# A change to a kernel

A Trainium2 kernel in raw Bass. Each change is traced through the code before it is run; then its result is given, and at the end why.

## The inputs

From the reference program:

~~~python
kernel_name = 'mk_seq_postln_d2_jaxref_r8_00c114'
~~~

The reference program's inputs, by name, type and shape:

~~~text
L0_attn_x: float32 [2, 1024, 256]
L0_attn_in_proj_w: float32 [1160, 256]
L0_attn_conv_w: float32 [640, 4]
L0_attn_conv_b: float32 [640]
L0_attn_dt_bias: float32 [8]
L0_attn_A_log: float32 [8]
L0_attn_D: float32 [8]
L0_attn_norm_w: float32 [512]
L0_attn_out_proj_w: float32 [256, 512]
L0_ffn_w1: float32 [704, 256]
L0_ffn_w2: float32 [704, 256]
L0_ffn_w3: float32 [256, 704]
L1_attn_W_qkv: float32 [256, 8192]
L1_attn_W_z: float32 [256, 4096]
L1_attn_W_b: float32 [256, 32]
L1_attn_W_a: float32 [256, 32]
L1_attn_conv_weight: float32 [8192, 4]
L1_attn_dt_bias: float32 [32]
L1_attn_A_log: float32 [32]
L1_attn_norm_w: float32 [128]
L1_attn_W_out: float32 [4096, 256]
L1_ffn_gate_w: float32 [704, 256]
L1_ffn_up_w: float32 [704, 256]
L1_ffn_down_w: float32 [256, 704]
L1_ffn_gate_s: float32 [704]
L1_ffn_up_s: float32 [704]
L1_ffn_down_s: float32 [256]
~~~

## The kernel

This version passes the check below. Parts that the changes do not touch are left out, as marked.

~~~python
from contextlib import ExitStack, contextmanager
import numpy as np
import concourse.bass as bass
from concourse import mybir
F32 = mybir.dt.float32
BF16 = mybir.dt.bfloat16
F32R = mybir.dt.float32r
I32 = mybir.dt.int32
ALU = mybir.AluOpType
ACT = mybir.ActivationFunctionType
AX = mybir.AxisListType.X
P = 128
B, L, D = 2, 1024, 256
KT = D // P
N = B * L
W = 512
C = 128
NC = L // C
# ... lines 19 to 21 left out
DI, DS, MH, HD = 512, 64, 8, 64
# ... lines 23 to 25 left out
HK, HV = 16, 32
HEADS = HK
R = HV // HK
U = NC * R
# ... lines 30 to 91 left out
def layernorm(nc, k, banks, r, x, part):
    G = r.shape[2] // W
    with ExitStack() as ctx:
# ... lines 95 to 99 left out
        with stage(nc, "mean_ready", "centred", "squared", "var_ready", "std_ready", "inv_ready",
# ... lines 101 to 122 left out
            def _(act):
                for g in range(G):
# ... lines 125 to 131 left out
                    act.activation(std[:, g % 2, :], banks[2 + g % 2][:, :], ACT.Sqrt,
                                   bias=k.eps5[:, :]).then_inc(std_ready, 1)
# ... lines 134 to 151 left out
def ffn(nc, k, banks, x, r, part, w_up, w_gate, w_down, ternary, scales=None):
    G = N // W
    with ExitStack() as ctx:
# ... lines 155 to 192 left out
        if ternary:
            size = sb("ffn_size", [P, 3])
            half = sb("ffn_half", [P, 2, 3])
# ... lines 196 to 333 left out
def projected_conv(nc, pairs, raw, steps, plain=()):
    S, T = len(steps), len(steps) + len(plain)
    with stage(nc, "product", "evacuated", "tapped", "ready", "chained") as (
# ... lines 337 to 349 left out
        def _(act):
# ... lines 351 to 354 left out
            for s, (w, cols, taps, bias, out) in enumerate(steps):
# ... lines 356 to 363 left out
                else:
                    act.activation(out, src, ACT.Identity, scale=taps[:, TAPS - 1:TAPS],
                                   bias=bias).then_inc(evacuated, 1)
# ... lines 367 to 376 left out
        def _(dve):
            n = 0
            for s, (w, cols, taps, bias, out) in enumerate(steps):
                m = w.shape[2]
                dve.wait_ge(evacuated, s + 1)
                for j in range(TAPS - 1):
                    if j:
                        dve.wait_ge(chained, n)
                    ins = dve.scalar_tensor_tensor(out=out, in0=raw[0:m, s % 2, j:j + L],
# ... lines 386 to 393 left out
def mamba_scalars(nc, k, banks, t, x):
    both = lambda ap: ap.rearrange("p (c b h) -> p c b h", b=B, h=MH)
    bias = t.per_head[:, 0, :].unsqueeze(1).unsqueeze(1).to_broadcast([P, NC, B, MH])
# ... lines 397 to 588 left out
def mamba(nc, k, banks, pairs, x, r, a):
    with ExitStack() as ctx:
        sb = lambda n, s: ctx.enter_context(nc.sbuf_tensor(n, s, F32))
        w = sb("m_w", [P, KT, MIN])
        wo = sb("m_wo", [P, DI // P, D])
# ... lines 594 to 601 left out
        S = sb("m_S", [DS, B, DI])
# ... lines 603 to 676 left out
S32 = 32
NB32 = C // S32
units = lambda m: m.rearrange("p c r l -> p (c r) l")
# ... lines 680 to 682 left out
def delta_scalars(nc, k, banks, t, a, x, b):
# ... lines 684 to 686 left out
    with stage(nc, "projected", "moved", "softened", "log_ready", "sums_ready", "rows_ready", "beta_exp",
# ... lines 688 to 706 left out
        def _(dve):
# ... lines 708 to 719 left out
            dve.tensor_scalar(t.beta[:, :, :], t.beta[:, :, :], 1.0, None, ALU.add).then_inc(step, 1)
# ... lines 721 to 726 left out
            for m in range(2):
                ins = dve.tensor_copy(t.rows[:, 0, m, :], banks[4 + m][:, 0:C])
            ins.then_inc(rows_moved, 1)
# ... lines 730 to 732 left out
        def _(act):
            act.wait_ge(moved, 1)
            act.activation(t.beta[:, :, :], t.beta[:, :, :], ACT.Exp, scale=-1.0).then_inc(beta_exp, 1)
            act.activation(t.u[:, 1, :, :], t.u[:, 0, :, :], ACT.Abs).then_inc(softened, 1)
            act.wait_ge(softened, 1)
            act.activation(t.u[:, 1, :, :], t.u[:, 1, :, :], ACT.Exp, scale=-1.0).then_inc(softened, 1)
            act.wait_ge(softened, 2)
            act.activation(t.u[:, 1, :, :], t.u[:, 1, :, :], ACT.Ln, bias=k.ones[:, 0:1]).then_inc(softened, 1)
            act.wait_ge(step, 4)
            for j, f in enumerate((NUPTO, AFTER, ALL)):
                act.activation(field(f), by_head(banks[1 + j][:, 0:NC * HV].rearrange("p (c h) -> p c h", h=HV)),
                               ACT.Exp).then_inc(softened, 1)
            act.wait_ge(rows_moved, 1)
            for m in range(2):
                ins = act.activation(t.rows[:, 1, m, :], banks[4 + m][:, 0:C], ACT.Exp)
            ins.then_inc(rows_moved, 1)
        @block.sync
        def _(sp):
            sp.wait_ge(rows_moved, 2)
            for f in range(2):
                for m in range(2):
                    sp.dma_start(a.rows[f, b, 4 * m:4 * m + 4, :, :].rearrange("c h l -> (c h) l"),
                                 t.rows[:, f, m, :]).then_inc(rows_stored, 16)
            sp.wait_ge(rows_stored, 64)
SEMAPHORES = (
    "keys_seen", "rest_ready", "news", "decayed", "news_moved", "state_add", "state_ready", "outs", "gated",
# ... lines 759 to 765 stand in the diff
class Step:
    def __init__(self, before, b, h, scan=False, follow=False, conv=False, past=False, load_wo=False, load_w=False):
        self.before, self.b, self.h, self.o = before, b, h, 1 - b
        self.hn = h if b == 0 else (h + 1 if h is not None else None)
        self.hc = h + 1 if h is not None else None
        self.scan, self.follow, self.conv, self.past = scan, follow, conv, past
        self.load_wo, self.load_w = load_wo, load_w
        names = []
        for c in range(NC):
            if scan:
# ... lines 776 to 778 left out
                    names.append(f"z{c + 1}")
            names += {0: ["nk", "nq"] if follow else [],
                      1: ["vt0", "vt1"] if follow else [],
                      2: (["vt2", "vt3"] if follow else []) + (["pyt0", "pyt1"] if past else []),
# ... lines 783 to 790 stand in the diff
        self.first = 1 if past else 0
        self.first_guess = 1 if follow or past else 0
        self.z = before.after if before else dict.fromkeys(SEMAPHORES, 0)
        here = dict.fromkeys(SEMAPHORES, 0)
        if scan:
            here.update(keys_seen=NC - 1, rest_ready=NC - 1, news=NC, decayed=NC - 1, news_moved=NC,
                        state_add=NC - 1, state_ready=NC - 1, outs=NC, gated=NC)
# ... lines 798 to 804 stand in the diff
        halves = int(past) + int(scan)
        sets = int(scan) + int(follow or past)
        here.update(y_squared=halves, y_summed=halves, var_ready=halves, y_normed=halves, guessed=sets,
                    newton=12 * sets, wo_in=16 if load_wo else 0, w_in=32 if load_w else 0)
        self.after = {n: self.z[n] + here[n] for n in SEMAPHORES}
def steps(nc, k, banks, t, a, x, *todo):
# ... lines 811 to 813 left out
    pair = lambda bank: bank[:, 0:R * P]
    flat = lambda m: m.rearrange("p r l -> p (r l)")
    wide = k.psum[:, 0:2, :].rearrange("p j l -> p (j l)")
    key, qe, V, K, PT, TT, mine, sc = ((lambda m: (lambda p: m[:, p]))(m) for m in (
        t.key, t.qe, t.V, t.K, t.PT, t.TT, t.mine, t.sc))
# ... lines 819 to 821 left out
    def since(eng, sem, n):
        if n > 0:
            eng.wait_ge(sem, n)
    with stage(nc, "spare_ready", "free6", "free7", *SEMAPHORES) as (
            block, spare_ready, free6, free7,
            keys_seen, rest_ready, news, decayed, news_moved, state_add, state_ready, outs, gated,
# ... lines 828 to 834 stand in the diff
        def _(sp):
            for it in plan:
                b, h, o, hn, hc, at, z, before = it.b, it.h, it.o, it.hn, it.hc, it.at, it.z, it.before
                scan, follow, conv, past = it.scan, it.follow, it.conv, it.past
                first, first_guess, load_wo, load_w = it.first, it.first_guess, it.load_wo, it.load_w
                spare = lambda n: banks[6 + at[n] % 2]
                given = lambda n: free[at[n] % 2]
                moved = lambda eng, n: eng.wait_ge(given(n), at[n] // 2 + 1)
                if follow:
                    since(sp, outs, z["outs"])
                    sp.dma_start(qe(o).rearrange("p c r l -> p c (r l)"),
                                 a.rows[1, o, :, bass.ds(R * hn, R), :].rearrange("c r l -> c (r l)").partition_broadcast(P)
                                 ).then_inc(decay_in, 16)
                    sp.dma_start(t.inv[:, :], a.seed).then_inc(seed_in, 16)
                    for q in range(NB32):
                        rows = slice(q * S32, (q + 1) * S32)
                        if q == 0:
                            sp.wait_ge(E_ready, z["E_ready"] + NC)
                        sp.dma_start(a.blocks[q].rearrange("u j i -> j u i"),
                                     units(t.E[:, :, :, :])[rows, :, rows]).then_inc(blocks_out, 16)
                    sp.wait_ge(blocks_out, z["blocks_out"] + 16 * NB32)
                    sp.wait_ge(spare_ready, at["nq"] + 1)
# ... lines 857 to 859 left out
                if load_wo:
                    if past:
                        sp.wait_ge(spare_ready, at["po1"] + 1)
                    sp.dma_start(t.wo[:, :, :], row(a.w_out, h).rearrange("o p k f -> p (o k) f")).then_inc(wo_in, 16)
                if conv:
                    if follow:
                        sp.wait_ge(PT_ready, z["PT_ready"] + 2)
# ... lines 867 to 869 left out
                if follow:
                    sp.wait_ge(solve_step, z["solve_step"] + STEPS)
                    for e in range(2):
                        sp.dma_start(a.solved.rearrange("q u (t e) i -> e (q u) t i", e=2)[e],
                                     t.inv[64 * e:64 * e + 64, :].rearrange("p (t i) -> p t i", i=S32)).then_inc(back_out, 16)
                    sp.wait_ge(back_out, z["back_out"] + 32)
                    for q in range(NB32):
                        rows = slice(q * S32, (q + 1) * S32)
                        sp.dma_start(t.TTc[rows, :, :], a.solved[q].rearrange("u k i -> k u i")).then_inc(back_in, 16)
                    for q in range(NB32):
                        rows = slice(q * S32, (q + 1) * S32)
# ... lines 881 to 896 left out
        def _(pool):
            for it in plan:
                b, h, o, hn, hc, at, z, before = it.b, it.h, it.o, it.hn, it.hc, it.at, it.z, it.before
                scan, follow, conv, past = it.scan, it.follow, it.conv, it.past
                first, first_guess, load_wo, load_w = it.first, it.first_guess, it.load_wo, it.load_w
                spare = lambda n: banks[6 + at[n] % 2]
                given = lambda n: free[at[n] % 2]
                moved = lambda eng, n: eng.wait_ge(given(n), at[n] // 2 + 1)
# ... lines 905 to 939 left out
                if follow:
# ... lines 941 to 943 left out
                    for r in range(R):
                        ins = pool.tensor_tensor(qe(o)[:, :, r, :], qe(o)[:, :, r, :], q, ALU.mult)
# ... lines 946 to 972 left out
        def _(pe):
            count = 0
            for it in plan:
                b, h, o, hn, hc, at, z, before = it.b, it.h, it.o, it.hn, it.hc, it.at, it.z, it.before
                scan, follow, conv, past = it.scan, it.follow, it.conv, it.past
                first, first_guess, load_wo, load_w = it.first, it.first_guess, it.load_wo, it.load_w
                spare = lambda n: banks[6 + at[n] % 2]
                given = lambda n: free[at[n] % 2]
                moved = lambda eng, n: eng.wait_ge(given(n), at[n] // 2 + 1)
                def take(name):
                    nonlocal count
                    assert at[name] == count, (name, names, count)
                    if count >= 2:
                        pe.wait_ge(free[count % 2], count // 2)
                    count += 1
                    return spare(name)
# ... lines 989 to 997 left out
                def gate(c):
# ... lines 999 to 1002 left out
                    mm.then_inc(spare_ready, 1)
# ... lines 1004 to 1011 left out
                def turn(name, parts):
# ... lines 1013 to 1015 left out
                    mm.then_inc(spare_ready, 1)
                def turn_y(name, half, i):
                    turn(name, [t.y[:, half, 2 * i + c, r * P:(r + 1) * P] for r in range(R) for c in range(2)])
                def project(name, i):
                    out = take(name)
                    for r in range(R):
                        mm = pe.matmul(out[:, :], t.wo[:, r, i * P:(i + 1) * P], t.yT[:, r, :], start=r == 0, stop=r == R - 1)
                    mm.then_inc(spare_ready, 1)
                for c in range(NC):
                    p = c % 2
                    if c == 0:
                        since(pe, w_in, z["w_in"])
                    if scan and c == 0:
                        gate(0)
                    if conv and c == 0:
                        piece(0, 0)
                        piece(0, 1)
                    if scan and c:
                        pe.wait_ge(state_ready, z["state_ready"] + c)
# ... lines 1035 to 1040 stand in the diff
                    if follow and c == 2:
                        pe.wait_ge(E_ready, z["E_ready"] + NC)
                        pe.wait_ge(silu_done, z["silu_done"] + 2)
                        gram(0, t.cq[:, :])
                    if follow and c == 3:
                        pe.wait_ge(PT_ready, z["PT_ready"] + 1)
                        gram(1, t.cq[:, :])
# ... lines 1048 to 1056 stand in the diff
                            pe.wait_ge(rest_ready, z["rest_ready"] + c)
                        rest = V(b)[:, 0, :] if c == 0 else t.rest[:, :]
                        for r in range(R):
                            mm = pe.matmul(banks[3][:, r * P:(r + 1) * P], TT(b)[:, c * R + r, :], rest[:, r * P:(r + 1) * P],
                                           start=True, stop=True)
                        mm.then_inc(news, 1)
                        if c:
                            pe.wait_ge(gated, z["gated"] + c)
# ... lines 1065 to 1070 stand in the diff
                        gram(0, key(o))
                    if conv and c and c % 2 == 0:
                        piece(c // 2, 2)
                        piece(c // 2, 3)
                    if scan and c < NC - 1:
                        pe.wait_ge(decayed, z["decayed"] + c + 1)
                        pe.matmul(pair(banks[2]), K(b)[:, c, :], t.Und[:, p, :], start=True, stop=True).then_inc(state_add, 1)
                    if scan:
                        if c == 0:
                            since(pe, gated, z["gated"])
                        pe.wait_ge(news_moved, z["news_moved"] + c + 1)
# ... lines 1082 to 1089 left out
                    if follow and c == 0:
                        out = take("nk")
                        pe.wait_ge(squared, z["squared"] + 1)
                        norm(out, t.E[:, 0:4, :, :].rearrange("p c r l -> p (c r l)")).then_inc(spare_ready, 1)
                    if conv and c == 0:
                        piece(0, 3)
                    if follow and c == 0:
                        out = take("nq")
                        pe.wait_ge(squared, z["squared"] + 2)
                        norm(out, t.blk[:, :]).then_inc(spare_ready, 1)
# ... lines 1100 to 1107 left out
                    if past and c == 3:
                        moved(pe, "pyt0")
                        moved(pe, "pyt1")
                        for i in range(KT):
                            project(f"po{i}", i)
                    if follow and c == 4:
                        for i in range(2):
                            turn(f"kt{i}", [cut(key(o), 4 * i + j) for j in range(4)])
                    if scan and c == 6:
                        pe.wait_ge(y_normed, z["y_normed"] + first + 1)
                        for i in range(2):
                            turn_y(f"yt{i}", 0, i)
# ... lines 1120 to 1166 stand in the diff
                b, h, o, hn, hc, at, z, before = it.b, it.h, it.o, it.hn, it.hc, it.at, it.z, it.before
                scan, follow, conv, past = it.scan, it.follow, it.conv, it.past
                first, first_guess, load_wo, load_w = it.first, it.first_guess, it.load_wo, it.load_w
                spare = lambda n: banks[6 + at[n] % 2]
                given = lambda n: free[at[n] % 2]
                moved = lambda eng, n: eng.wait_ge(given(n), at[n] // 2 + 1)
                def silu(i, dst, src):
                    act.activation(dst, src, ACT.Silu).then_inc(silu_done, 1)
                def square_y(n, half):
                    act.activation(t.yq[:, :], t.y[:, half, :, :].rearrange("p c u -> p (c u)"), ACT.Square).then_inc(y_squared, 1)
                def move_yT(name, i):
                    act.wait_ge(spare_ready, at[name] + 1)
                    act.activation(t.yT[:, :, 2 * i * C:2 * (i + 1) * C], spare(name).rearrange("p (r l) -> p r l", r=R),
                                   ACT.Copy, scale=t.nw[:, 0:1]).then_inc(given(name), 1)
                def gate(c):
                    act.wait_ge(spare_ready, at[f"z{c}"] + 1)
                    since(act, gated, z["gated"] + c - 1)
                    act.activation(t.z[:, c % 2, :], pair(spare(f"z{c}")), ACT.Silu).then_inc(given(f"z{c}"), 1)
                for c in range(NC):
                    p = c % 2
                    if follow and c == 0:
                        since(act, keys_seen, z["keys_seen"])
                        since(act, tapped, z["tapped"] - 3)
                        silu(0, key(o), t.ck[:, :])
                    if scan:
                        act.wait_ge(news, z["news"] + c + 1)
                        since(act, outs, z["outs"] + c - 1)
                    if scan and c < NC - 1:
                        for r in range(R):
                            ins = act.activation(t.Und[:, p, r * P:(r + 1) * P], banks[3][:, r * P:(r + 1) * P], ACT.Copy,
                                                 scale=sc(b)[:, 2, c, r:r + 1])
                        ins.then_inc(decayed, 1)
                    if scan:
# ... lines 1200 to 1205 stand in the diff
                    if scan and c == 0:
                        gate(0)
                    if follow and c == 0:
                        since(act, tapped, z["tapped"])
                        silu(1, t.cq[:, :], t.cq[:, :])
                        act.wait_ge(silu_done, z["silu_done"] + 2)
                        act.activation(t.blk[:, :], t.cq[:, :], ACT.Square).then_inc(squared, 1)
                    if past and c == 0:
                        since(act, gated, z["gated"])
                        square_y(0, 1)
                    if scan and c < NC - 1:
# ... lines 1217 to 1220 left out
                    if conv and c % 2 == 0:
# ... lines 1222 to 1225 left out
                        if follow:
                            if s == 1:
                                act.wait_ge(spare_ready, at["vt3"] + 1)
# ... lines 1229 to 1237 left out
                    if follow and c == 4:
                        for i in range(2):
                            act.wait_ge(spare_ready, at[f"kt{i}"] + 1)
                            act.activation(K(o)[:, 4 * i:4 * i + 4, :].rearrange("p c a -> p (c a)"), spare(f"kt{i}")[:, :],
                                           ACT.Copy).then_inc(given(f"kt{i}"), 1)
                    if scan and c == 4:
                        act.wait_ge(gated, z["gated"] + 4)
                        if past:
                            act.wait_ge(spare_ready, at["po1"] + 1)
                        square_y(first, 0)
                    if scan and c == 6:
                        act.wait_ge(y_summed, z["y_summed"] + first + 1)
                        for i in range(2):
# ... lines 1251 to 1276 stand in the diff
                b, h, o, hn, hc, at, z, before = it.b, it.h, it.o, it.hn, it.hc, it.at, it.z, it.before
                scan, follow, conv, past = it.scan, it.follow, it.conv, it.past
                first, first_guess, load_wo, load_w = it.first, it.first_guess, it.load_wo, it.load_w
                spare = lambda n: banks[6 + at[n] % 2]
                given = lambda n: free[at[n] % 2]
                moved = lambda eng, n: eng.wait_ge(given(n), at[n] // 2 + 1)
                def tap(s, j):
# ... lines 1284 to 1288 left out
                    dve.scalar_tensor_tensor(out=out[:, j:], in0=wide[:, 0:L - j], scalar=t.taps[:, s, TAPS - 1 - j:TAPS - j],
                                             in1=out[:, j:], op0=ALU.mult, op1=ALU.add).then_inc(
                                                 tapped if j == TAPS - 1 else chained, 1)
                def weigh(half, f, out, ready):
                    dve.wait_ge(grams, z["grams"] + (1 if f else 3) + half)
                    for c in range(4 * half, 4 * half + 4):
                        for r in range(R):
                            ins = dve.scalar_tensor_tensor(out=out[:, c, r, :], in0=cut(banks[5], c % 4),
                                                           scalar=t.sc[:, o, f, c, r:r + 1], in1=t.G[:, c, r, :],
                                                           op0=ALU.mult, op1=ALU.mult)
                        if f:
                            ins.then_inc(ready, 1)
                    if not f:
                        ins.then_inc(ready, 1)
                def guess(out, m):
                    return dve.tensor_scalar(out.bitcast(I32), m.bitcast(I32), -0.5, MAGIC, ALU.mult, ALU.add)
                def rms(n, var):
                    dve.wait_ge(y_squared, z["y_squared"] + n)
                    dve.tensor_reduce(t.ss[:, :], t.yq[:, :].rearrange("p (g u) -> p g u", u=P), AX, ALU.add).then_inc(y_summed, 1)
                    dve.wait_ge(y_summed, z["y_summed"] + n)
                    dve.tensor_scalar(var, t.ss[:, :], 1.0 / P, 1e-6, ALU.mult, ALU.add).then_inc(var_ready, 1)
                def move_v(m):
                    dve.wait_ge(spare_ready, at[f"vt{m}"] + 1)
                    for i in range(2):
                        c = 2 * m + i
                        ins = dve.tensor_scalar(V(o)[:, c, :], spare(f"vt{m}")[:, i * R * P:(i + 1) * R * P],
                                                t.root[:, c:c + 1], None, ALU.mult)
                    ins.then_inc(given(f"vt{m}"), 1)
                def add(name, i, at_col):
                    dve.wait_ge(spare_ready, at[name] + 1)
                    cols = t.acc[:, i, at_col:at_col + W]
                    dve.tensor_tensor(cols, cols, spare(name)[:, :], ALU.add).then_inc(given(name), 1)
                for c in range(NC):
                    p = c % 2
                    if scan and c:
                        dve.wait_ge(keys_seen, z["keys_seen"] + c)
                        dve.wait_ge(news, z["news"] + c)
                        for r in range(R):
                            ins = dve.scalar_tensor_tensor(out=t.rest[:, r * P:(r + 1) * P], in0=banks[2][:, r * P:(r + 1) * P],
# ... lines 1328 to 1333 stand in the diff
                        weigh(0, 0, PT(o), PT_ready)
                    if conv and c % 2:
                        tap(c // 2, 1)
                    if scan:
# ... lines 1338 to 1341 left out
                        elif c < NC - 1:
                            for r in range(R):
                                ins = dve.scalar_tensor_tensor(out=t.S[:, r, :], in0=t.S[:, r, :],
                                                               scalar=t.mine[:, b, ALL, c, r:r + 1],
                                                               in1=banks[2][:, r * P:(r + 1) * P], op0=ALU.mult, op1=ALU.add)
                            ins.then_inc(state_ready, 1)
                        dve.wait_ge(outs, z["outs"] + c + 1)
                        moved(dve, f"z{c}")
                        if past and c == 4:
                            dve.wait_ge(spare_ready, at["pyt1"] + 1)
# ... lines 1352 to 1356 left out
                    if follow and c == 0:
                        dve.wait_ge(spare_ready, at["nk"] + 1)
                        dve.wait_ge(mine_ready, z["mine_ready"] + 1)
                        dve.tensor_scalar(t.sums[:, 0, :], spare("nk")[:, 0:NC], 1e-6, None, ALU.add).then_inc(given("nk"), 1)
# ... lines 1361 to 1373 left out
                    if follow and c == 0:
                        dve.wait_ge(spare_ready, at["nq"] + 1)
                        dve.tensor_scalar(t.sums[:, 1, :], spare("nq")[:, 0:NC], 1e-6, float(P), ALU.add, ALU.mult
                                          ).then_inc(given("nq"), 1)
# ... lines 1378 to 1380 left out
                    if (follow or past) and c == 0:
                        guess(t.roots[:, :, :], t.sums[:, :, :]).then_inc(guessed, 1)
# ... lines 1383 to 1385 left out
                    if follow and c == 1:
                        dve.wait_ge(roots, z["roots"] + 1)
                        move_v(0)
                        move_v(1)
                    if follow and c == 3:
                        weigh(1, 0, PT(o), PT_ready)
                    if past and c == 3:
                        for i in range(KT):
                            add(f"po{i}", i, o * L + W)
                    if scan and c == 5:
                        rms(first + 1, t.var[:, :])
                        dve.wait_ge(var_ready, z["var_ready"] + first + 1)
                        guess(t.rstd[:, :], t.var[:, :]).then_inc(guessed, 1)
                    if follow and c == 6:
                        dve.wait_ge(back_in, z["back_in"] + 16 * 2 * NB32)
                        for q, at_col in ((0, 0), (1, S32), (2, 0)):
# ... lines 1402 to 1425 stand in the diff
        sb = lambda n, s: ctx.enter_context(nc.sbuf_tensor("d_" + n, s, F32))
        t.acc = sb("acc", [P, KT, N])
        t.tab = sb("tab", [P, B, HK, FIELDS, NC, R])
        t.taps_all = sb("taps_all", [P, HK, 4, TAPS])
        t.nw = sb("nw", [P, 1])
        t.w, t.wz, t.wo = sb("w", [P, KT, 4 * P]), sb("wz", [P, KT, R * P]), sb("wo", [P, R, D])
        t.far = sb("far", [P, P])
        with ExitStack() as early:
# ... lines 1434 to 1437 left out
            t.rows = sb2("rows", [P, 2, 2, C])
            t.eye = sb2("eye", [P, 2, S32 // 2, S32])
            with stage(nc, "loaded", "decayed", "zeroed", "eye_drawn", "eye_stored") as (
                    block, loaded, decayed, zeroed, eye_drawn, eye_stored):
                @block.sync
                def _(sp):
# ... lines 1444 to 1449 left out
                    for e in range(2):
                        half = slice(64 * e, 64 * e + 64)
                        sp.dma_start(a.seed[half], t.eye[half, e, :, :].rearrange("p t i -> p (t i)")).then_inc(eye_stored, 16)
# ... lines 1453 to 1455 left out
                def _(act):
                    act.wait_ge(loaded, 80)
                    act.activation(t.nega[:, :], t.heads[:, 1, :], ACT.Exp).then_inc(decayed, 1)
# ... lines 1459 to 1477 left out
        t.taps, t.ngc = sb("taps", [P, 4, TAPS]), sb("ngc", [P, NC, R])
        t.mine, t.sc = sb("mine", [P, B, FIELDS, NC, R]), sb("sc", [P, B, 3, NC, R])
        t.ik, t.root, t.iq = sb("ik", [P, NC]), sb("root", [P, NC]), sb("iq", [P, B, NC])
        t.sums, t.roots, t.spare = (sb(n, [P, 3, NC]) for n in ("sums", "roots", "spare"))
# ... lines 1482 to 1485 left out
        t.V, t.TT = sb("V", [P, B, NC, R * P]), sb("TT", [P, B, U, C])
        t.G, t.E = sb("G", [P, NC, R, C]), sb("E", [P, NC, R, C])
        t.Tc, t.TTc = sb("Tc", [P, U, 64]), sb("TTc", [P, U, S32])
        t.blk, t.inv, t.prod = sb("blk", [P, S32 * S32]), sb("inv", [P, S32 * S32 // 2]), sb("prod", [P, S32 * S32 // 2])
        t.X64, t.X32 = t.blk[:, :].rearrange("p (u i) -> p u i", i=64), t.prod[:, :].rearrange("p (u i) -> p u i", i=S32)
        t.y, t.yq = sb("y", [P, 2, NC // 2, R * P]), sb("yq", [P, NC // 2 * R * P])
        t.yT = t.yq[:, :].rearrange("p (r l) -> p r l", r=R)
        t.z, t.rest = sb("z", [P, 2, R * P]), sb("rest", [P, R * P])
        t.Un, t.Und, t.S = sb("Un", [P, 2, R * P]), sb("Und", [P, 2, R * P]), sb("S", [P, R, P])
# ... lines 1495 to 1517 left out
        k.upto, k.after, k.later_block = sb("upto", [P, P]), sb("after", [P, P]), sb("later_block", [P, P])
# ... lines 1519 to 1524 left out
        banks = [k.psum[:, i, :] for i in range(8)]
# ... lines 1526 to 1552 left out
def layout(i):
    t = lambda m: np.ascontiguousarray(np.asarray(m).T)
    g = {n: np.asarray(v) for n, v in i.items()}
    rows = lambda *v: np.ascontiguousarray(np.broadcast_to(np.stack(v), (P, len(v), len(v[0]))))
# ... lines 1557 to 1583 left out
def build(nc, arrays, parts="mfdg"):
# ... lines 1585 to 1594 left out
    a.rows = nc.dram_tensor("rows", (2, B, NC, HV, C), F32, kind="Internal").ap()
# ... lines 1596 to 1608 left out
~~~

## The check

Each version is built for the chip and then run in the instruction-level simulator with its race detector on. The run must end, and the outputs must be finite and agree with the reference within bounds. A version can fail by a data race, a semaphore race, a deadlock, NaN or inf, wrong values, a read of memory that it has not written, or a refusal by the build. The simulator fills memory that was never written with NaN and refuses most reads of bytes that still belong to an earlier tile.

## Change 1, to the kernel above

~~~diff
--- before.py
+++ after.py
@@ -759,7 +759,7 @@
     "silu_done", "squared", "scales", "grams", "E_ready", "PT_ready",
     "mine_ready", "taps_ready", "ngc_ready", "rows_in", "decay_in", "qe_ready", "masked", "G_ready",
     "product", "started", "chained", "tapped", "blocks_out", "blocks_in", "seed_in", "solve_step",
-    "back_out", "back_in", "turned", "y_moved",
+    "back_out", "back_in", "turned", "joined", "x_moved", "y_moved", "t_moved",
     "y_squared", "y_summed", "var_ready", "guessed", "roots", "newton", "y_normed", "wo_in", "w_in")
 STEPS = 2 * (S32 - 1)
 BODY = 3
@@ -783,8 +783,7 @@
                       3: ["po0", "po1"] if past else [],
                       4: ["kt0", "kt1"] if follow else [],
                       6: (["yt0", "yt1"] if scan else []) + (["x32"] if follow else []),
-                      7: (["y32"] if follow else []) + (["o0", "o1"] if scan else [])
-                      + (["x64a", "x64b", "t64a", "t64b"] if follow else [])}.get(c, [])
+                      7: (["y32"] if follow else []) + (["o0", "o1"] if scan else [])}.get(c, [])
         base = before.uses if before else 0
         self.at = {n: base + i for i, n in enumerate(names)}
         self.uses = base + len(names)
@@ -798,7 +797,7 @@
         if follow:
             here.update(silu_done=4, squared=2, scales=2, grams=4, E_ready=NC, PT_ready=2,
                         mine_ready=1, decay_in=16, qe_ready=1, blocks_out=16 * NB32, blocks_in=32, seed_in=16,
-                        solve_step=STEPS, back_out=32, back_in=32 * NB32, turned=1, y_moved=1, roots=1)
+                        solve_step=STEPS, back_out=32, back_in=32 * NB32, turned=1, joined=4, x_moved=3, y_moved=1, t_moved=3, roots=1)
         if conv:
             here.update(taps_ready=1, ngc_ready=1, rows_in=16, masked=2, G_ready=2, product=4, started=4,
                         chained=8, tapped=4)
@@ -828,7 +827,7 @@
             silu_done, squared, scales, grams, E_ready, PT_ready,
             mine_ready, taps_ready, ngc_ready, rows_in, decay_in, qe_ready, masked, G_ready,
             product, started, chained, tapped, blocks_out, blocks_in, seed_in, solve_step,
-            back_out, back_in, turned, y_moved,
+            back_out, back_in, turned, joined, x_moved, y_moved, t_moved,
             y_squared, y_summed, var_ready, guessed, roots, newton, y_normed, wo_in, w_in):
         free = (free6, free7)
         @block.sync
@@ -1035,6 +1034,16 @@
                         if c > 1:
                             pe.wait_ge(rest_ready, z["rest_ready"] + c - 1)
                         pe.matmul(pair(banks[2]), cut(key(b), c), flat(t.S[:, :, :]), start=True, stop=True).then_inc(keys_seen, 1)
+                    if follow and c == 7:
+                        out = take("y32")
+                        pe.wait_ge(x_moved, z["x_moved"] + 1)
+                        moved(pe, "x32")
+                        for u in range(U):
+                            to = slice(u * S32, (u + 1) * S32)
+                            pe.matmul(banks[5][32:64, to], t.TTc[32:64, u, :], t.X32[32:64, u, :], start=True, stop=True)
+                            pe.matmul(out[64:96, to], t.X32[96:128, u, :], t.TTc[96:128, u, :], start=True, stop=True)
+                            mm = pe.matmul(banks[5][0:32, to], t.X32[32:64, u, :], t.TTc[32:64, u, :], start=True, stop=True)
+                        mm.then_inc(spare_ready, 1)
                     if follow and c == 1:
                         pe.wait_ge(E_ready, z["E_ready"] + NC // 2)
                         gram(1, key(o))
@@ -1048,9 +1057,8 @@
                     if conv and c and c % 2 == 0:
                         piece(c // 2, 0)
                         piece(c // 2, 1)
-                    if scan and c == 0:
-                        since(pe, free6, (it.before.uses + 1) // 2 if before else 0)
-                        since(pe, free7, it.before.uses // 2 if before else 0)
+                    if c == 0:
+                        since(pe, t_moved, z["t_moved"])
                     if scan:
                         since(pe, news_moved, z["news_moved"] + c)
                         if c:
@@ -1065,6 +1073,11 @@
                             for r in range(R):
                                 pe.matmul(banks[4][:, r * P:(r + 1) * P], qe(b)[:, c, r, :], t.S[:, r, :],
                                           start=r == 0, stop=False)
+                    if scan and c == 7:
+                        moved(pe, "yt0")
+                        moved(pe, "yt1")
+                        since(pe, wo_in, z["wo_in"] + (16 if load_wo else 0))
+                        project("o0", 0)
                     if follow and c == 0:
                         since(pe, PT_ready, z["PT_ready"])
                         pe.wait_ge(silu_done, z["silu_done"] + 1)
@@ -1120,47 +1133,48 @@
                     if follow and c == 6:
                         out = take("x32")
                         pe.wait_ge(turned, z["turned"] + 1)
-                        for g in (0, 2):
-                            lo, hi = slice(g * S32, (g + 1) * S32), slice((g + 1) * S32, (g + 2) * S32)
-                            for u in range(U):
-                                mm = pe.matmul(out[hi, u * S32:(u + 1) * S32], units(t.E[:, :, :, :])[lo, u, hi],
-                                               t.Tc[lo, u, 0:S32], start=True, stop=True)
+                        since(pe, PT_ready, z["PT_ready"] + 2)
+                        for u in range(U):
+                            to = slice(u * S32, (u + 1) * S32)
+                            pe.matmul(banks[5][32:64, to], units(t.E[:, :, :, :])[0:32, u, 32:64], t.Tc[0:32, u, 0:S32],
+                                      start=True, stop=True)
+                            mm = pe.matmul(out[96:128, to], units(t.E[:, :, :, :])[64:96, u, 96:128], t.Tc[64:96, u, 0:S32],
+                                           start=True, stop=True)
                         mm.then_inc(spare_ready, 1)
                     if follow and c == 7:
-                        out = take("y32")
-                        moved(pe, "x32")
-                        for g in (0, 2):
-                            lo, hi = slice(g * S32, (g + 1) * S32), slice((g + 1) * S32, (g + 2) * S32)
-                            for u in range(U):
-                                if g == 0:
-                                    pe.matmul(out[hi, u * S32:(u + 1) * S32], t.TTc[hi, u, :], t.X32[hi, u, :],
-                                              start=True, stop=True)
-                                mm = pe.matmul(out[lo, u * S32:(u + 1) * S32], t.X32[hi, u, :], t.TTc[hi, u, :],
-                                               start=True, stop=True)
-                        mm.then_inc(spare_ready, 1)
+                        lo, hi = slice(0, 64), slice(64, 128)
+                        def x64(bank, u):
+                            return pe.matmul(bank[hi, u % 8 * 64:(u % 8 + 1) * 64], units(t.E[:, :, :, :])[lo, u, hi],
+                                             t.Tc[lo, u, :], start=True, stop=True)
+                        def t64(bank, u):
+                            return pe.matmul(bank[lo, u % 8 * 64:(u % 8 + 1) * 64], t.X64[hi, u, :], TT(o)[hi, u, hi],
+                                             start=True, stop=True)
+                        pe.wait_ge(y_moved, z["y_moved"] + 1)
+                        pe.wait_ge(t_moved, z["t_moved"] + 1)
+                        for u in range(8):
+                            mm = x64(banks[5], u)
+                        mm.then_inc(joined, 1)
                     if scan and c == 7:
-                        moved(pe, "yt0")
-                        moved(pe, "yt1")
-                        since(pe, wo_in, z["wo_in"] + (16 if load_wo else 0))
-                        for i in range(KT):
-                            project(f"o{i}", i)
+                        out = take("o1")
+                        pe.matmul(out[:, :], t.wo[:, 0, P:2 * P], t.yT[:, 0, :], start=True, stop=False)
                     if follow and c == 7:
-                        lo, hi = slice(0, 64), slice(64, 128)
-                        pe.wait_ge(y_moved, z["y_moved"] + 1)
-                        for i, name in enumerate(("x64a", "x64b")):
-                            out = take(name)
-                            for u in range(8):
-                                mm = pe.matmul(out[hi, u * 64:(u + 1) * 64], units(t.E[:, :, :, :])[lo, 8 * i + u, hi],
-                                               t.Tc[lo, 8 * i + u, :], start=True, stop=True)
-                            mm.then_inc(spare_ready, 1)
+                        pe.wait_ge(x_moved, z["x_moved"] + 2)
                         moved(pe, "y32")
-                        for i, name in enumerate(("t64a", "t64b")):
-                            out = take(name)
-                            moved(pe, ("x64a", "x64b")[i])
-                            for u in range(8):
-                                mm = pe.matmul(out[lo, u * 64:(u + 1) * 64], t.X64[hi, 8 * i + u, :],
-                                               TT(o)[hi, 8 * i + u, hi], start=True, stop=True)
-                            mm.then_inc(spare_ready, 1)
+                        if scan:
+                            pe.wait_ge(news_moved, z["news_moved"] + NC)
+                        for u in range(8):
+                            mx = x64(banks[3], 8 + u)
+                            if u == 7:
+                                mx.then_inc(joined, 1)
+                            mt = t64(banks[5], u)
+                        mt.then_inc(joined, 1)
+                    if scan and c == 7:
+                        pe.matmul(out[:, :], t.wo[:, 1, P:2 * P], t.yT[:, 1, :], start=False, stop=True).then_inc(spare_ready, 1)
+                    if follow and c == 7:
+                        pe.wait_ge(x_moved, z["x_moved"] + 3)
+                        for u in range(8):
+                            mm = t64(banks[3], 8 + u)
+                        mm.then_inc(joined, 1)
         @block.scalar
         def _(act):
             for it in plan:
@@ -1200,6 +1214,7 @@
                         act.activation(t.Un[:, p, :], pair(banks[3]), ACT.Copy).then_inc(news_moved, 1)
                     if c == 0:
                         since(act, spare_ready, before.uses if before else 0)
+                        since(act, joined, z["joined"])
                     if follow and c == 0:
                         act.wait_ge(silu_done, z["silu_done"] + 1)
                         act.activation(t.E[:, 0:4, :, :].rearrange("p c r l -> p (c r l)"), key(o), ACT.Square).then_inc(squared, 1)
@@ -1251,26 +1266,31 @@
                             move_yT(f"yt{i}", i)
                     if follow and c == 6:
                         act.wait_ge(spare_ready, at["x32"] + 1)
-                        for g in (1, 3):
-                            rows = slice(g * S32, (g + 1) * S32)
-                            ins = act.activation(t.X32[rows, :, :], spare("x32")[rows, :].rearrange("p (u i) -> p u i", i=S32),
-                                                 ACT.Copy)
-                        ins.then_inc(given("x32"), 1)
+                        for rows, bank in ((slice(32, 64), banks[5]), (slice(96, 128), spare("x32"))):
+                            act.activation(t.X32[rows, :, :], bank[rows, :].rearrange("p (u i) -> p u i", i=S32),
+                                           ACT.Copy).then_inc(x_moved if rows.start == 32 else given("x32"), 1)
+                    def exps(first_unit, end):
+                        for u in range(first_unit, end):
+                            g = units(t.G[:, :, :, :])[:, u, :]
+                            ins = act.activation(g, g, ACT.Exp, bias=t.ngc[:, u // R, u % R:u % R + 1])
+                        return ins
+                    def move_x64(n, bank):
+                        act.wait_ge(joined, z["joined"] + n + 1)
+                        act.activation(t.X64[64:128, 8 * n:8 * n + 8, :], bank[64:128, :].rearrange("p (u i) -> p u i", i=64),
+                                       ACT.Copy).then_inc(x_moved, 1)
                     if conv and c == 7:
                         act.wait_ge(ngc_ready, z["ngc_ready"] + 1)
+                        act.wait_ge(masked, z["masked"] + 1)
+                        exps(0, U // 2).then_inc(G_ready, 1)
                         act.wait_ge(masked, z["masked"] + 2)
-                    for half in range(2):
-                        if conv and c == 7:
-                            for u in range(U // 2 * half, U // 2 * (half + 1)):
-                                g = units(t.G[:, :, :, :])[:, u, :]
-                                ins = act.activation(g, g, ACT.Exp, bias=t.ngc[:, u // R, u % R:u % R + 1])
-                            ins.then_inc(G_ready, 1)
-                        if follow and c == 7 and half == 0:
-                            for i, name in enumerate(("x64a", "x64b")):
-                                act.wait_ge(spare_ready, at[name] + 1)
-                                act.activation(t.X64[64:128, 8 * i:8 * i + 8, :],
-                                               spare(name)[64:128, :].rearrange("p (u i) -> p u i", i=64),
-                                               ACT.Copy).then_inc(given(name), 1)
+                    if follow and c == 7:
+                        move_x64(0, banks[5])
+                    if conv and c == 7:
+                        exps(U // 2, U // 2 + 3)
+                    if follow and c == 7:
+                        move_x64(1, banks[3])
+                    if conv and c == 7:
+                        exps(U // 2 + 3, U).then_inc(G_ready, 1)
         @block.vector
         def _(dve):
             for it in plan:
@@ -1328,6 +1348,12 @@
                                                            scalar=t.mine[:, b, NUPTO, c, r:r + 1],
                                                            in1=V(b)[:, c, r * P:(r + 1) * P], op0=ALU.mult, op1=ALU.add)
                         ins.then_inc(rest_ready, 1)
+                    if follow and c == 7:
+                        dve.wait_ge(spare_ready, at["y32"] + 1)
+                        grid, grid5 = (m.rearrange("p (u i) -> p u i", i=S32) for m in (spare("y32"), banks[5]))
+                        dve.tensor_copy(t.Tc[32:64, :, 0:S32], grid5[32:64]).then_inc(y_moved, 1)
+                        dve.tensor_copy(TT(o)[0:32, :, 32:64], grid5[0:32]).then_inc(t_moved, 1)
+                        dve.tensor_copy(TT(o)[64:96, :, 96:128], grid[64:96]).then_inc(given("y32"), 1)
                     if follow and c == 1:
                         weigh(1, 1, t.E, E_ready)
                     if follow and c == 2:
@@ -1402,24 +1428,22 @@
                             rows = slice(q * S32, (q + 1) * S32)
                             ins = dve.transpose(t.Tc[rows, :, at_col:at_col + S32], t.TTc[rows, :, :])
                         ins.then_inc(turned, 1)
-                    if follow and c == 7:
-                        dve.wait_ge(spare_ready, at["y32"] + 1)
-                        grid = spare("y32").rearrange("p (u i) -> p u i", i=S32)
-                        dve.tensor_copy(t.Tc[32:64, :, 0:S32], grid[32:64]).then_inc(y_moved, 1)
-                        dve.tensor_copy(TT(o)[0:32, :, 32:64], grid[0:32])
-                        dve.tensor_copy(TT(o)[64:96, :, 96:128], grid[64:96]).then_inc(given("y32"), 1)
                     if conv and c == 7:
                         tap(3, 2)
                     if scan and c == 7:
-                        for i in range(KT):
-                            add(f"o{i}", i, b * L)
+                        add("o0", 0, b * L)
                     if conv and c == 7:
                         tap(3, 3)
+                    def move_t64(i, bank):
+                        dve.wait_ge(joined, z["joined"] + i + 3)
+                        dve.tensor_copy(TT(o)[0:64, 8 * i:8 * i + 8, 64:128],
+                                        bank[0:64, :].rearrange("p (u i) -> p u i", i=64)).then_inc(t_moved, 1)
                     if follow and c == 7:
-                        for i, name in enumerate(("t64a", "t64b")):
-                            dve.wait_ge(spare_ready, at[name] + 1)
-                            dve.tensor_copy(TT(o)[0:64, 8 * i:8 * i + 8, 64:128],
-                                            spare(name)[0:64, :].rearrange("p (u i) -> p u i", i=64)).then_inc(given(name), 1)
+                        move_t64(0, banks[5])
+                    if scan and c == 7:
+                        add("o1", 1, b * L)
+                    if follow and c == 7:
+                        move_t64(1, banks[3])
 def delta(nc, k, banks, x, a):
     t = Names()
     with ExitStack() as ctx:
~~~

### Trace

1. Hunks in order.
- `SEMAPHORES` gains `joined`, `x_moved`, `t_moved`.
- Spare-bank uses `x64a/b`, `t64a/b` leave slot 7.
- Follow counts become `joined=4, x_moved=3, y_moved=1, t_moved=3`.
- The stage unpack gets the same names.
- PE: the y32 work moves to just after the `keys_seen` matmul of c=7, using `banks[5]` and the spare.
- PE, c=0: the free6/free7 waits become a `t_moved` wait.
- PE: `o0` moves up, after the first part of outs.
- PE: x32 now splits between `banks[5]` and the spare; x64/t64 use `banks[5]` and `banks[3]`; `o1` is split around them.
- Act: a `joined` wait at c=0; the x32 move is split; exps and x64 moves are interleaved, with the first half of G after `masked` 1.
- DVE: y32 copies move up; `o0`, t64, `o1`, t64 follow.

2. Names and counts. Tuple and unpack both read `back_out, back_in, turned, joined, x_moved, y_moved, t_moved`, so they align. `joined`: x64 on bank 5 gives 1, `mx` at u=7 gives 2, `mt` gives 3, the last t64 gives 4. `x_moved`: x32 rows 32:64 give 1, two `move_x64` give 3. `t_moved`: the copy to `TT[0:32]` gives 1, two `move_t64` give 3. Each semaphore is raised by one engine only. All agree with `here`.

3. Spare order. With scan and follow, slot 6 is z7, yt0, yt1, x32 and slot 7 is y32, o0, o1. PE takes y32 at the top of c=7, o0 after the news matmul, o1 later: the same order, so the `at[name] == count` assertion holds and `spare_ready` rises in that order. y32 reuses yt1's bank, o0 reuses x32's, o1 reuses y32's; `take` waits for the earlier release each time. Without scan only y32 remains in slot 7.

4. Is `banks[5]` free at x32? Its printed readers in this step ahead of x32 are `weigh` for E and PT. PE waits `PT_ready, z + 2`, which follows the second PT weigh, the fourth gram. E_ready at NC was already awaited at c=2. The bank is free.

5. x32 values and rows. u=0 and u=15 write columns 0:32 and 480:512, exactly one 512-column bank. The bank 5 matmul reads partitions 0:32 and writes 32:64; the spare one reads 64:96 and writes 96:128. Two row tiles, but two banks, so the row-tile collision does not arise. The increment is on the last matmul; the Trainium skill (TensorE) states that matmuls complete in program order, so Act's read of bank 5 is covered. Act then raises `x_moved` for rows 32:64 and x32's release for rows 96:128.

6. y32. PE waits both before it reads X32[32:64] and X32[96:128]. The bank 5 outputs 32:64 and 0:32 both come from row tile 32, the spare output 64:96 from row tile 96. Bank 5 [32:64] is overwritten only after `x_moved` 1, meaning Act has read it. The three products are those of the old loop: TTcᵀX for g=0, XᵀTTc for g=0 and g=2. DVE reads after `spare_ready`, from matching partitions, into Tc[32:64], TT[0:32] and TT[64:96]. The matmul still outstanding reads none of those.

7. x64 on bank 5. PE waits `y_moved` 1 and `t_moved` 1. That gives Tc[32:64, 0:32] its data and means DVE has read both parts of bank 5. Then 8 matmuls of 64 columns from rows 0:64 write partitions 64:128. Act's `move_x64(0)` waits `joined` 1. The earlier row-tile-32 writes to this bank finished before DVE copied them.

8. Interleaved loop. `mx` writes bank 3 [64:128] from rows 0:64; `mt` writes bank 5 [0:64] from rows 64:128. Could bank 3 still be under Act's read of the last news? `pe.wait_ge(news_moved, z["news_moved"] + NC)` closes that for `Un`; the `Und` reads end at c=6, earlier on Act. Bank 5: `x_moved` 2 means Act has finished reading, so the row tile changes only after the earlier writes landed. t64 needs X64 units 0..7 (`x_moved` 2) and TT[64:96, 96:128] (`moved(pe, "y32")`, raised on that very copy). Act reads bank 3 after `joined` 2, when all eight `mx` are done and PE writes only bank 5 or the o1 spare.

9. The last t64 writes bank 3 [0:64] after `x_moved` 3, so Act has left bank 3 and units 8..15 of X64 exist. DVE reads bank 5 at `joined` 3 and bank 3 at `joined` 4. Bank 3 then has no concurrent user.

10. The o1 group. `start=True, stop=False` opens it in the spare; the x64/t64 starts between touch banks 3 and 5 only, and a start clears bits only in its own bank and quadrants. The second matmul accumulates correctly. o0 runs while the `banks[4]` group is open, again a different bank. yT and wo waits stand before o0 and so precede o1 too.

11. Deadlock at c=7. PE's y32 needs only Act's c=6 work, which needs x32, which needs `turned` from DVE's c=6. DVE does rest(7), which needs `keys_seen` 7 (issued before y32) and news 7; then y32. PE's news 8 follows, Act moves it, PE finishes outs, then x64. Act: masked 1, exps, masked 2, `joined` 1, `joined` 2. DVE: o0, taps, `joined` 3, o1, `joined` 4. PE's order is joined 1, o1 first half, joined 2 and 3, o1 second half, joined 4. Each wait has its producer ahead, with no cycle on the printed lines.

12. Removed waits at the next c=0. `since(pe, t_moved, z["t_moved"])` comes before the news matmul on bank 3 and before `gram(0, ...)` on bank 5, and covers TT(b) and DVE's reads of both banks. The TT[64:96] copy was awaited by `moved(pe, "y32")`. K and V moves were released on spares that later `take` calls awaited. The o0/o1 adds lose this wait, but z0 and the following take wait for them on reuse. gate and piece ahead of it use the spares and `wide`, not banks 3 or 5.

13. Buffers reused next step. Act's square writes E and blk; x64 reads E, t64 reads blk. `spare_ready` no longer covers the last eight t64, but `since(act, joined, z["joined"])` demands all four increments before the square. TTc and Tc are rewritten only after the solve, and prod from the solve's first step on, all downstream of that. DVE itself awaited `joined` 4 before its later transposes to Tc.

14. The earlier exps. `exps(0, U // 2)` covers units 0..7 (chunks 0..3) after `masked` 1, formerly `masked` 2. Does the first mask cover just those chunks? Pool's masking lines are left out, so this cannot be closed; two increments match the two halves in `G_ready=2`. The second half splits 8..10 and 11..15, nothing missed, with the increment on the last.

15. Weighing. No fault appears on the printed lines. The riskiest new access is x64 into bank 3 beside the news traffic; it closes by `news_moved + NC` before it and the `t_moved` wait at the next c=0. The remaining doubt is the unseen mask split. Forecast: the version should pass.

Verdict before the run: it passes the check (chance of passing: 82 in 100).

### Result

The version passed the check. It also gave the right result on a Trainium2 chip.

## Why change 1 passed

A near version failed with a data race:

~~~text
RaceCondition: Single-core race (core 0)
READ(d_TT) without proper synchronization with prior op WRITE(d_TT) which is DVE instruction #434, but this READ is only synchronized with DVE instructions through #433.
Prior Instruction I-3014 : DVE TensorCopy out=[dt.float32@d_TT_set+262240:[[4096, 32], [128, 16], [1, 32]]] in=[dt.float32@psum_set+265728:[[4096, 32], [1, 512]]]  update:S[free7]++1
Current Instruction I-2793 :  PE Matmult out=[dt.float32@psum_set+2560:[[4096, 64], [1, 64]]] in=[dt.float32@d_TT_set+262208:[[4096, 64], [1, 64]], dt.float32@d_blk_set+65536:[[1024, 64], [1, 64]]] start_tensor_calc=True stop_tensor_calc=True tile_size=(64, 64) tile_position=(64, 0) 
~~~

From that version to this one:

~~~diff
--- before.py
+++ after.py
@@ -1160,4 +1160,5 @@
                     if follow and c == 7:
                         pe.wait_ge(x_moved, z["x_moved"] + 2)
+                        moved(pe, "y32")
                         if scan:
                             pe.wait_ge(news_moved, z["news_moved"] + NC)
~~~

Most easily broken is the read of `TT(o)[hi, u, hi]` in `t64`. It takes partitions 64:128, columns 64:128, and DVE fills part of them late with `dve.tensor_copy(TT(o)[64:96, :, 96:128], grid[64:96]).then_inc(given("y32"), 1)`. That copy raises neither `y_moved` nor `t_moved`. Those sit on the two copies ahead of it, so PE's waits for `y_moved` 1 and `t_moved` 1 stop one instruction short. `x_moved` 2 comes from Act, which waits on `joined`, not on this copy.

The line that holds is `moved(pe, "y32")` before the loop. It waits for the increment on the copy itself. In a step with scan, `take("o1")` ahead of the loop already waits for that same increment, because o1 reuses y32's bank, so the line decides only in a step with follow and no scan.

The near version differs by that line alone, and its message names the pair. The write I-3014 updates `free7` and starts at 262240 = 64 × 4096 + 96. The read I-2793 starts at 262208 = 64 × 4096 + 64 and writes PSUM at 2560 = 5 × 512, so it is `t64(banks[5], 0)`. It was ordered with DVE only through #433, likely the `t_moved` copy, while the write is #434.

The deciding rule comes from the message: a PE read needs a wait that reaches the DVE write itself, not an earlier one on that engine. The listed version passed the simulator and, by a separate run, gave the right result on the chip. The near version on a chip: not run.

The trace in hindsight. Step 8 decided it, naming `TT[64:96, 96:128]` and `moved(pe, "y32")`, "raised on that very copy". Step 15 ranked bank 3 as riskiest, while the near run broke on TT.

Step 11 has two errors. "PE's y32 needs only Act's c=6 work" holds for the block's own waits, but ahead of it on PE's queue stand DVE's `state_ready` 7 and `rest_ready` 6. "o0, taps" should be `tap(3, 2)`, o0, `tap(3, 3)`. Neither makes a cycle.

Step 13's claim about prod rests on left-out solver lines. Step 14's mask split also rests on left-out lines; the pass shows no fault there under the check.

To carry over. When a block wait is replaced by semaphores on single copies, check for each matmul operand that the wait reaches the last copy writing any part of it, not an earlier copy on the same engine.
